# A change to a kernel

A Trainium2 kernel in Tile for eight cores. Each change is traced through the code before it is run; then its result is given, and at the end why.

## The inputs

From the reference program:

~~~python
kernel_name = 'mk_conv_preact_d1_conv_nchw256_269d1e'
_drawn_inputs = setup_float32
def setup_float32(seed: int = 0):
    np.random.seed(seed)
    _w = jnp.asarray
    def _rec_inputs():
        import jax
        import jax.numpy as jnp
        _gk = jax.random.key(0)
        x = -0.0003957 + 1 * jax.random.normal(jax.random.fold_in(_gk, 1), (16, 256, 56, 56), jnp.float32)
        return x
    x = _rec_inputs()
    def _L0_conv_setup():
        import jax, jax.numpy as jnp
        import numpy as np
        from jax import lax
        key = jax.random.key(0)
        k1, k2, k3 = jax.random.split(key, 3)
        N, Cin, H, W = (16, 256, 56, 56)
        K, Cout, ks = (4, 256, 3)
        x = jax.random.normal(k1, (N, Cin, H, W), dtype=jnp.float32)
        weight = jax.random.normal(k2, (K, Cout, Cin, ks, ks), dtype=jnp.float32)
        att_w = jax.random.normal(k3, (K, Cin), dtype=jnp.float32) * 0.02
        att_b = jnp.zeros((K,), dtype=jnp.float32)
        return {'x': x, 'weight': weight, 'att_w': att_w, 'att_b': att_b}
    _L0_conv_all = _L0_conv_setup()
    _L0_conv_in = {k: v for k, v in _L0_conv_all.items() if k in ('weight', 'att_w', 'att_b', )}
    del _L0_conv_all
    return {
        "x": x,
        "L0_conv_weight": _L0_conv_in["weight"],
        "L0_conv_att_w": _L0_conv_in["att_w"],
        "L0_conv_att_b": _L0_conv_in["att_b"],
    }
def setup_float32(seed=0):
    import zlib
    import numpy as np
    out = dict(_drawn_inputs(seed))
    spreads = {'L0_conv_att_b': (0.0, 0.319)}
    factors = {'L0_conv_att_w': 21.764}
    for name, (base, spread) in spreads.items():
        noise = np.random.default_rng([zlib.crc32(name.encode()), seed]).standard_normal(out[name].shape)
        drawn = base * np.exp(spread * noise) if base else spread * noise
        out[name] = jnp.asarray(drawn.astype(out[name].dtype))
    for name, factor in factors.items():
        out[name] = (out[name] * factor).astype(out[name].dtype)
    return out
def setup_inputs():
    return {k: jnp.asarray(v).astype(jnp.bfloat16) for k, v in setup_float32(0).items()}
~~~

## The kernel

This version passes the check below.

~~~python
from concourse import mybir
from concourse.libnrt import PhysicalAddress, logical_to_physical_core_id, get_dma_mask_from_physical
BF = mybir.dt.bfloat16
F32 = mybir.dt.float32
ADD = mybir.AluOpType.add
SUB = mybir.AluOpType.subtract
MUL = mybir.AluOpType.mult
ACTF = mybir.ActivationFunctionType
POOL = mybir.EngineType.Pool
SP = mybir.EngineType.SP
PE = mybir.EngineType.PE
ACT = mybir.EngineType.Activation
DVE = mybir.EngineType.DVE
P = 128
NI = 2
HW = 56
GW = 4 * HW
PITCH = 60
BLOCKS = [(0, 4), (4, 3), (7, 4), (11, 3)]
MAXG = 4
EPS = 1e-5
TAPS = [[1.0, 1.0, 1.0, 1.0, 1.0, 0.0], [0.5, -0.5, 2.0, -2.0], [0.25, 0.25, 4.0, 4.0, 1.0]]
TAP_J = [(0, 6), (1, 5), (1, 6)]
TAP_T = [(0, 6), (6, 10), (10, 15)]
EVAC12, EVAC34 = -8.0 / 15.0, 1.0 / 30.0
def input_shard_spec():
    return {"x": (("core_a", "core_b", "hbm"), None, None, None)}
def kernel(tc, ins, outs):
    nc = tc.nc
    out = outs[0]
    x_d, w_d, aw_d, ab_d = ins["x"], ins["L0_conv_weight"], ins["L0_conv_att_w"], ins["L0_conv_att_b"]
    steps = [(i, c, b, 0, BLOCKS[b][1]) for i in range(NI) for c in range(2) for b in range(4)]
    steps[-1:] = [(1, 1, 3, 0, 2), (1, 1, 3, 2, 1)]
    nsteps = len(steps)
    with (
        tc.sbuf_pool(name="const", bufs=1) as cp,
        tc.sbuf_pool(name="work", bufs=2) as wp,
        tc.psum_pool(name="ps", bufs=4) as pp,
        tc.manual_schedule(engines={PE, ACT, DVE, SP, POOL}),
    ):
        X = [cp.tile([P, 2, HW * HW], BF, name=f"x{i}") for i in range(NI)]
        W = [cp.tile([P, 4, 2, 128 * 9], BF, name=f"w{c}") for c in range(2)]
        V = [cp.tile([P, 6, 2, n, PITCH], BF, name=f"v{b}") for b, (_, n) in enumerate(BLOCKS)]
        U = [cp.tile([P, 6, 6, 128], BF, name=f"u{c}") for c in range(2)]
        D = [cp.tile([P, 15, 32], BF, name=f"d{i}") for i in range(NI)]
        LAND = {4: [cp.tile([P, 7, 4 * GW], BF, name=f"land4{i}") for i in range(3)],
                3: [cp.tile([P, 7, 3 * GW], BF, name=f"land3{i}") for i in range(2)]}
        slots, used, grants = [], {4: [], 3: []}, {}
        for st, (*_, n) in enumerate(steps):
            size = 4 if n == 4 else 3
            ring, users = LAND[size], used[size]
            if len(users) >= len(ring):
                grants[st] = users[-len(ring)]
            slots.append(ring[len(users) % len(ring)])
            users.append(st)
        gsem = {st: nsteps + j for j, st in enumerate(grants)}
        lsem = nsteps + len(grants)
        NQ = 4
        nq = HW * HW // NQ
        def load_x(i):
            for q in range(NQ):
                for h in ((1, 0) if q != 2 else (0, 1)):
                    nc.sync.dma_start(
                        out=X[i][:, h, q * nq:(q + 1) * nq],
                        in_=x_d[i, h * 128:(h + 1) * 128, q * 14:(q + 1) * 14, :].rearrange("c h w -> c (h w)"),
                    )
        def load_w(c):
            for h in range(2):
                for k in range(4):
                    nc.sync.dma_start(
                        out=W[c][k * 32:(k + 1) * 32, :, h, :],
                        in_=w_d[k, c * 128:(c + 1) * 128, h * 128:(h + 1) * 128, :, :].rearrange("(g o) i a b -> o g (i a b)", g=4),
                    )
        load_x(0)
        load_w(0)
        load_w(1)
        load_x(1)
        aw = cp.tile([4, 256], BF, name="aw")
        nc.gpsimd.dma_start(out=aw[:], in_=aw_d[:, :])
        ab = cp.tile([4, 1], BF, name="ab")
        nc.gpsimd.dma_start(out=ab[:], in_=ab_d[:].rearrange("(k o) -> k o", o=1))
        ones = cp.tile([P, P], F32, name="ones")
        nc.vector.memset(ones[:], 1.0)
        dummy = cp.tile([P, 1], F32, name="dummy")
        nc.scalar.activation(out=dummy[:], in_=ones[:, 0:1], func=ACTF.Sigmoid)
        sel = cp.tile([4, P], BF, name="sel")
        nc.gpsimd.memset(sel[:], 1.0)
        nc.gpsimd.affine_select(out=sel[:], in_=sel[:], pattern=[[1, P]], compare_op=mybir.AluOpType.is_ge,
                                fill=0.0, base=0, channel_multiplier=-32)
        nc.gpsimd.affine_select(out=sel[:], in_=sel[:], pattern=[[-1, P]], compare_op=mybir.AluOpType.is_ge,
                                fill=0.0, base=31, channel_multiplier=32)
        blk = cp.tile([P, 32], BF, name="blk")
        nc.gpsimd.memset(blk[:], 0.0)
        for k in range(4):
            nc.gpsimd.affine_select(out=blk[:], in_=blk[:], pattern=[[-1, 32]], compare_op=mybir.AluOpType.not_equal,
                                    fill=1.0, base=-32 * k, channel_multiplier=1)
        gmat = cp.tile([P, P], F32, name="gmat")
        nc.gpsimd.memset(gmat[:], 0.125)
        g3 = gmat[:].rearrange("p (g e) -> p g e", e=8)
        nc.gpsimd.affine_select(out=g3, in_=g3, pattern=[[-8, 16], [0, 8]], compare_op=mybir.AluOpType.is_ge,
                                fill=0.0, base=0, channel_multiplier=1)
        nc.gpsimd.affine_select(out=g3, in_=g3, pattern=[[8, 16], [0, 8]], compare_op=mybir.AluOpType.is_ge,
                                fill=0.0, base=7, channel_multiplier=-1)
        mhalf = cp.tile([P, 2], F32, name="mhalf")
        nc.gpsimd.memset(mhalf[:], -0.5)
        for v in V:
            v4 = v[:].rearrange("p j h g w -> p (j h g) w")
            nc.gpsimd.memset(v4[:, :, 0:2], 0.0)
            nc.gpsimd.memset(v4[:, :, 58:60], 0.0)
        awR = cp.tile([P, 2, P], F32, name="awR")
        abP = cp.tile([P, 1], F32, name="abP")
        mask = cp.tile([P, 15, 32], BF, name="mask")
        def att_consts():
            pst = pp.tile([P, 2, 512], F32, tag="ps", name="pst")
            for h in range(2):
                nc.tensor.matmul(pst[:, 0, h * P:(h + 1) * P], lhsT=aw[:, h * 128:(h + 1) * 128], rhs=sel[:], start=True, stop=True)
            nc.tensor.matmul(pst[:, 0, 2 * P:2 * P + 1], lhsT=sel[:], rhs=ab[:], start=True, stop=True)
            nc.scalar.copy(out=awR[:].rearrange("p h k -> p (h k)"), in_=pst[:, 0, 0:2 * P])
            nc.scalar.copy(out=abP[:], in_=pst[:, 0, 2 * P:2 * P + 1])
        S = {}
        def stat_tiles(i):
            S[i] = dict(
                st6=cp.tile([P, 2, 8, 6], F32, name=f"st6_{i}"), mv=cp.tile([P, 2], F32, name=f"mv{i}"),
                me=cp.tile([P, 2, 2], F32, name=f"me{i}"), g=cp.tile([P, 2, 2], F32, name=f"g{i}"),
                var=cp.tile([P, 2], F32, name=f"var{i}"), sc=cp.tile([P, 2], F32, name=f"sc{i}"),
                bi=cp.tile([P, 2], F32, name=f"bi{i}"), pd=cp.tile([P, 2], F32, name=f"pd{i}"),
                po=cp.tile([P, 2], F32, name=f"po{i}"), att=cp.tile([P, 1], F32, name=f"att{i}"),
                sc4=cp.tile([P, 2], F32, name=f"sc4_{i}"), bi4=cp.tile([P, 2], F32, name=f"bi4_{i}"),
            )
        def stat(i, h, q, n):
            nc.vector.bn_stats(out=S[i]["st6"][:, h, q, :], in_=X[i][:, h, q * n:(q + 1) * n])
        def stat_end(i, h, n):
            t = S[i]
            me = t["me"]
            nc.vector.bn_aggr(out=me[:, :, h], in_=t["st6"][:, h, 0:n, :].rearrange("p a b -> p (a b)"))
            nc.vector.scalar_tensor_tensor(out=me[:, 1, h:h + 1], in0=me[:, 0, h:h + 1], scalar=me[:, 0, h:h + 1],
                                           in1=me[:, 1, h:h + 1], op0=MUL, op1=ADD)
        def stats_first():
            t = S[0]
            acc = cp.tile([P, 2, NQ], F32, name="acc")
            for q in range(NQ - 1):
                xq = X[0][:, 1, q * nq:(q + 1) * nq]
                junk = wp.tile([P, nq], BF, name="junk", bufs=1)
                nc.scalar.activation(out=junk[:], in_=xq, func=ACTF.Copy, scale=1.0 / (HW * HW), accum_out=acc[:, 0, q:q + 1])
                junk = wp.tile([P, nq], BF, name="junk", bufs=1)
                nc.scalar.activation(out=junk[:], in_=xq, func=ACTF.Square, scale=1.0 / HW, accum_out=acc[:, 1, q:q + 1])
            h = nq // 2
            for q in range(6):
                stat(0, 0, q, h)
            for q in range(6, 8):
                stat(0, 1, q, h)
            mv = t["mv"]
            nc.vector.bn_aggr(out=mv[:], in_=t["st6"][:, 1, 6:8, :].rearrange("p a b -> p (a b)"))
            nc.vector.scalar_tensor_tensor(out=mv[:, 1:2], in0=mv[:, 0:1], scalar=mv[:, 0:1], in1=mv[:, 1:2], op0=MUL, op1=ADD)
            nc.vector.tensor_scalar(out=acc[:, :, 3], in0=mv[:], scalar1=1.0 / NQ, scalar2=None, op0=MUL)
            for q in range(6, 8):
                stat(0, 0, q, h)
            stat_end(0, 0, 8)
            nc.vector.tensor_reduce(out=t["me"][:, :, 1:2], in_=acc[:], axis=mybir.AxisListType.X, op=ADD)
        def norm_a(i):
            t = S[i]
            me, g, var = t["me"], t["g"], t["var"]
            psg = pp.tile([P, 2, 512], F32, tag="ps", name="psg")
            nc.tensor.matmul(psg[:, 0, 0:4], lhsT=gmat[:], rhs=me[:].rearrange("p a b -> p (a b)"), start=True, stop=True)
            nc.vector.tensor_copy(out=g[:].rearrange("p a b -> p (a b)"), in_=psg[:, 0, 0:4])
            nc.vector.tensor_tensor(out=var[:], in0=g[:, 0, :], in1=g[:, 0, :], op=MUL)
            nc.vector.tensor_tensor(out=var[:], in0=g[:, 1, :], in1=var[:], op=SUB)
            nc.vector.tensor_scalar(out=var[:], in0=var[:], scalar1=0.0, scalar2=EPS, op0=mybir.AluOpType.max, op1=ADD)
            nc.gpsimd.tensor_tensor(out=t["sc"][:], in0=var[:], in1=mhalf[:], op=mybir.AluOpType.pow)
            nc.vector.tensor_tensor(out=t["pd"][:], in0=me[:, 0, :], in1=g[:, 0, :], op=SUB)
            nc.vector.tensor_tensor(out=t["po"][:], in0=t["pd"][:], in1=t["sc"][:], op=MUL)
            nc.vector.scalar_tensor_tensor(out=t["bi"][:], in0=g[:, 0, :], scalar=-1.0, in1=t["sc"][:], op0=MUL, op1=MUL)
            nc.vector.tensor_scalar(out=t["sc4"][:], in0=t["sc"][:], scalar1=4.0, scalar2=None, op0=MUL)
            nc.vector.tensor_scalar(out=t["bi4"][:], in0=t["bi"][:], scalar1=4.0, scalar2=None, op0=MUL)
        def norm_b(i):
            t = S[i]
            psa = pp.tile([P, 2, 512], F32, tag="ps", name="psa")
            for h in range(2):
                nc.tensor.matmul(psa[:, 0, 0:1], lhsT=awR[:, h, :], rhs=t["po"][:, h:h + 1], start=(h == 0), stop=(h == 1))
            nc.scalar.activation(out=t["att"][:], in_=psa[:, 0, 0:1], func=ACTF.Sigmoid, bias=abP[:])
        def norm_c(i):
            nc.vector.tensor_scalar(out=D[i][:], in0=mask[:], scalar1=S[i]["att"][:], scalar2=None, op0=MUL)
        def agg(i, c):
            for hk in range(6):
                h, kw = divmod(hk, 3)
                ps = pp.tile([P, 2, 512], F32, tag="ps", name="psw")
                for g in range(4):
                    q, o = divmod(g, 2)
                    dst = ps[:, q, 0:384].rearrange("p (j o) -> p j o", j=6)
                    wv = W[c][:, g, h, :].rearrange("p (i t) -> p i t", t=9)
                    for kh in range(3):
                        (j0, j1), (t0, t1) = TAP_J[kh], TAP_T[kh]
                        nc.tensor.matmul(dst[:, j0:j1, o * 32:(o + 1) * 32], lhsT=wv[:, :, kh * 3 + kw], rhs=D[i][:, t0:t1, :],
                                         start=(kh == 0), stop=(kh == 2))
                src = ps[:, :, 0:384].rearrange("p q (j o) -> p q j o", j=6)
                dst = U[c][:, hk].rearrange("p j (q o) -> p q j o", q=2)
                nc.scalar.copy(out=dst, in_=src)
        def xform(i, b):
            g0, n = BLOCKS[b]
            v, x, t = V[b], X[i], S[i]
            xn = wp.tile([P, 2, 4 * MAXG + 4, HW], BF, name="xn")
            lo = 1 if g0 == 0 else 0
            hi = 4 * n + 1 if 4 * (g0 + n) == HW else 4 * n + 2
            if lo:
                nc.vector.memset(xn[:, :, 0, :], 0.0)
            if hi < 4 * n + 2:
                nc.vector.memset(xn[:, :, hi, :], 0.0)
            a = (4 * g0 - 1 + lo) * HW
            x4 = wp.tile([P, 2, MAXG, 3 * HW], BF, name="x4")
            xq = wp.tile([P, 2, MAXG, 3 * HW], BF, name="xq")
            for h in range(2):
                xo = xn[:, h, lo:hi, :].rearrange("p r w -> p (r w)")
                xi = x[:, h, a:a + (hi - lo) * HW]
                if (i, b, h) == (0, 0, 0):
                    nc.vector.tensor_scalar(out=xo, in0=xi, scalar1=t["sc"][:, h:h + 1], scalar2=t["bi"][:, h:h + 1],
                                            op0=MUL, op1=ADD)
                else:
                    nc.scalar.activation(out=xo, in_=xi, func=ACTF.Identity, scale=t["sc"][:, h:h + 1], bias=t["bi"][:, h:h + 1])
            for h in range(2):
                xg = x[:, h, 4 * g0 * HW:4 * (g0 + n) * HW].rearrange("p (g e) -> p g e", e=GW)[:, :, 0:3 * HW]
                if (i, b, h) == (0, 0, 0):
                    nc.vector.tensor_scalar(out=x4[:, h, 0:n, :], in0=xg, scalar1=t["sc4"][:, h:h + 1], scalar2=t["bi4"][:, h:h + 1],
                                            op0=MUL, op1=ADD)
                else:
                    nc.scalar.activation(out=x4[:, h, 0:n, :], in_=xg, func=ACTF.Identity, scale=t["sc4"][:, h:h + 1],
                                         bias=t["bi4"][:, h:h + 1])
            def d(j, rows):
                return xn[:, :, j:j + 4 * n, :].rearrange("p h (g r) w -> p h g (r w)", r=4)[:, :, :, 0:rows * HW]
            nc.vector.tensor_scalar(out=xq[:, :, 0:n, :], in0=d(1, 3), scalar1=0.25, scalar2=None, op0=MUL)
            ta = wp.tile([P, 2 * MAXG, 3, HW], BF, name="ta", bufs=1)
            tb = wp.tile([P, 2 * MAXG, 2, HW], BF, name="tb", bufs=1)
            tcc = wp.tile([P, 2 * MAXG, 2, HW], BF, name="tcc", bufs=1)
            def hg(z):
                return z[:, 0:2 * n].rearrange("p (h g) r w -> p h g (r w)", h=2)
            nc.vector.tensor_tensor(out=hg(ta), in0=d(3, 3), in1=x4[:, :, 0:n, :], op=SUB)
            nc.vector.tensor_tensor(out=hg(tcc), in0=d(3, 2), in1=xq[:, :, 0:n, 0:2 * HW], op=SUB)
            eng = nc.vector if (i, b) == (0, 0) else nc.gpsimd
            eng.tensor_tensor(out=hg(tb), in0=d(0, 2), in1=xq[:, :, 0:n, HW:3 * HW], op=SUB)
            a1, a2, a3 = (ta[:, 0:2 * n, r, :] for r in range(3))
            c1, c2 = (tcc[:, 0:2 * n, r, :] for r in range(2))
            nc.vector.tensor_scalar(out=a1, in0=a1, scalar1=0.5, scalar2=None, op0=MUL)
            nc.vector.tensor_scalar(out=c1, in0=c1, scalar1=2.0, scalar2=None, op0=MUL)
            def o(j):
                return v[:, j].rearrange("p h g w -> p (h g) w")[:, :, 2:58]
            nc.vector.tensor_tensor(out=o(1), in0=a2, in1=a1, op=ADD)
            nc.vector.tensor_tensor(out=o(2), in0=a2, in1=a1, op=SUB)
            nc.vector.tensor_tensor(out=o(3), in0=c2, in1=c1, op=ADD)
            nc.vector.tensor_tensor(out=o(4), in0=c2, in1=c1, op=SUB)
            v05 = v[:, 0:6:5].rearrange("p j h g w -> p j (h g) w")[:, :, :, 2:58]
            eng.tensor_tensor(out=v05, in0=ta[:, 0:2 * n, 1:3, :].rearrange("p g r w -> p r g w"),
                              in1=tb[:, 0:2 * n].rearrange("p g r w -> p r g w"), op=ADD)
        def conv(s):
            i, c, b, gl, n = steps[s]
            v = V[b]
            g0 = BLOCKS[b][0] + gl
            e = n * HW
            m = MAXG * HW
            acc = []
            for pair, scale in (((1, 2), EVAC12), ((3, 4), EVAC34), ((0, 5), 1.0)):
                ps = pp.tile([P, 2, 512], F32, tag="ps", name="psc")
                for q, j in enumerate(pair):
                    for hk in range(6):
                        h, kw = divmod(hk, 3)
                        nc.tensor.matmul(ps[:, q, 0:e], lhsT=U[c][:, hk, j, :], rhs=v[:, j, h, gl:gl + n, 1 + kw:57 + kw],
                                         start=(hk == 0), stop=(hk == 5))
                z = wp.tile([P, 2, m], BF, name=f"z{pair[0]}")
                nc.scalar.mul(out=z[:, :, 0:e], in_=ps[:, :, 0:e], mul=scale)
                acc.append(z)
            st = []
            for z, f in zip(acc, (0.5, 2.0)):
                w = wp.tile([P, 2, m], BF, name=f"st{len(st)}", bufs=1)
                nc.vector.tensor_tensor(out=w[:, 0, 0:e], in0=z[:, 0, 0:e], in1=z[:, 1, 0:e], op=ADD)
                nc.vector.tensor_tensor(out=w[:, 1, 0:e], in0=z[:, 0, 0:e], in1=z[:, 1, 0:e], op=SUB)
                nc.vector.tensor_scalar(out=w[:, 1, 0:e], in0=w[:, 1, 0:e], scalar1=f, scalar2=None, op0=MUL)
                st.append(w)
            q1 = wp.tile([P, 2, m], BF, name="q1", bufs=1)
            nc.vector.tensor_scalar(out=q1[:, :, 0:e], in0=st[0][:, :, 0:e], scalar1=0.25, scalar2=None, op0=MUL)
            q2 = wp.tile([P, 2, m], BF, name="q2", bufs=1)
            nc.vector.tensor_scalar(out=q2[:, :, 0:e], in0=st[1][:, :, 0:e], scalar1=4.0, scalar2=None, op0=MUL)
            r = wp.tile([P, 4, m], BF, name="r")
            nc.vector.tensor_tensor(out=r[:, 0:2, 0:e], in0=st[0][:, :, 0:e], in1=st[1][:, :, 0:e], op=ADD)
            nc.vector.tensor_tensor(out=r[:, 2:4, 0:e], in0=q1[:, :, 0:e], in1=q2[:, :, 0:e], op=ADD)
            nc.vector.tensor_tensor(out=r[:, 0:4:3, 0:e], in0=r[:, 0:4:3, 0:e], in1=acc[2][:, :, 0:e], op=ADD)
            y = wp.tile([P, MAXG, 4, HW], BF, name="y", bufs=4)
            xv = X[i][:, c, 4 * g0 * HW:4 * (g0 + n) * HW].rearrange("p (g r w) -> p r g w", g=n, r=4)
            eng = nc.vector if s == 0 or s >= nsteps - 3 else nc.gpsimd
            eng.tensor_tensor(out=y[:, 0:n].rearrange("p g r w -> p r g w"),
                              in0=r[:, :, 0:e].rearrange("p r (g w) -> p r g w", g=n), in1=xv, op=ADD)
            return y
        def ship(s, y):
            i, c, b, gl, n = steps[s]
            row = 4 * (BLOCKS[b][0] + gl)
            buf = slots[s][:, :, 0:n * GW]
            ysrc = y[:, 0:n].rearrange("p g r w -> p (g r w)")
            for arm in tc.SwitchCoreId([POOL, SP], n=128):
                rank = arm.logical % 8
                base = arm.logical - rank
                phys = [logical_to_physical_core_id(base + r, arm.node_id_4) for r in range(8)]
                if rank == 0:
                    if s == 0:
                        cc.wait_entry_barrier(synchronizes=[])
                    k = sum(bin(get_dma_mask_from_physical(phys[r], phys[0])).count("1") for r in range(1, 8))
                    cc.wait_inc(cc.sems[s], k, acquire=[buf])
                    o = out[:, c * 128:(c + 1) * 128, row:row + 4 * n, :].rearrange("n c h w -> c n (h w)")
                    nc.sync.dma_start(out=o[:, i, :], in_=ysrc)
                    nc.sync.dma_start(out=o[:, 2 + i:16:2, :], in_=buf)
                    for st, before in grants.items():
                        if before + 2 == s:
                            for r in range(1, 8):
                                pa = PhysicalAddress.from_phys(phys[r], node_id=arm.node_id_4)
                                m = get_dma_mask_from_physical(phys[0], phys[r])
                                cc.remote_sem_update(cc.sems[gsem[st]], pid=pa.pnc, routing_id=pa.rid, dma_engine_mask=m & -m,
                                                     release=[slots[st][:]], local_sem=cc.sems[lsem])
                    if s == nsteps - 1:
                        cc.wait_inc(cc.sems[lsem], 7 * len(grants), block_collective=True)
                else:
                    pa = PhysicalAddress.from_phys(phys[0], node_id=arm.node_id_4)
                    m = get_dma_mask_from_physical(phys[rank], phys[0])
                    if s in grants:
                        cc.wait_inc(cc.sems[gsem[s]], 1, acquire_for_writing=[slots[s][:]], block_collective=True)
                    cc.remote_dma(buf[:, rank - 1, :], ysrc, remote_sem=cc.sems[s],
                                  pid=pa.pnc, routing_id=pa.rid, dma_engine_mask=m)
        bufs = [t[:] for ring in LAND.values() for t in ring]
        with tc.collective(replica_groups=[list(range(8))], shared_outs=bufs, sems=lsem + 1) as cc:
            stat_tiles(0)
            stat_tiles(1)
            stats_first()
            att_consts()
            norm_a(0)
            for t, f in enumerate(f for tap in TAPS for f in tap):
                nc.vector.tensor_scalar(out=mask[:, t, :], in0=blk[:], scalar1=f, scalar2=None, op0=MUL)
            norm_b(0)
            norm_c(0)
            xform(0, 0)
            agg(0, 0)
            for s in range(nsteps):
                if s < 3:
                    xform(0, s + 1)
                if 5 <= s <= 8:
                    xform(1, s - 5)
                ship(s, conv(s))
                if s == 0:
                    agg(0, 1)
                if 1 <= s <= 3:
                    for q in range(5 * (s - 1), min(14, 5 * s)):
                        stat(1, q // 7, q % 7, 448)
                if s == 3:
                    stat_end(1, 0, 7)
                    stat_end(1, 1, 7)
                    norm_a(1)
                if s == 4:
                    norm_b(1)
                    norm_c(1)
                if s == 6:
                    agg(1, 0)
                if s == 10:
                    agg(1, 1)
~~~

## The check

Each version is built for the chip and then run in the instruction-level simulator with its race detector on. The run must end, and the outputs must be finite and agree with the reference within bounds. A version can fail by a data race, a semaphore race, a deadlock, NaN or inf, wrong values, a read of memory that it has not written, or a refusal by the build. The simulator fills memory that was never written with NaN and refuses most reads of bytes that still belong to an earlier tile. Tile gives a tile its slot at its first write; tiles of one tag take their slots in the order in which the code first writes them, while other ready work may be reordered; a deadlock over slots is found when the kernel is built. The race detector takes semaphore waits and drains, with what follows from them, as order. Queue order serves between TensorE's matmuls and transposes, except in the row-tile case below; on another engine it does not order a compute instruction's write after an earlier compute instruction's read, whatever the distance. It also counts as data races, when nothing orders them, two engines on one PSUM bank and 32-partition quadrant, reads included; two matmuls from different row tiles of one tiling mode into one bank and quadrant; and two Pool instructions in which different Q7 cores both read or both write the same 16 partitions, the cores being counted from each operand's start partition. A wait on an engine's compute instruction covers its earlier compute instructions. Most reads of SBUF or PSUM bytes last written under another tensor's name are refused, padding included.

## Change 1, to the kernel above

~~~diff
--- before.py
+++ after.py
@@ -29,7 +29,8 @@
     nc = tc.nc
     out = outs[0]
     x_d, w_d, aw_d, ab_d = ins["x"], ins["L0_conv_weight"], ins["L0_conv_att_w"], ins["L0_conv_att_b"]
-    steps = [(i, c, b, 0, BLOCKS[b][1]) for i in range(NI) for c in range(2) for b in range(4)]
+    steps = [(i, c, b, 0, BLOCKS[b][1]) for i in range(NI)
+             for c, b in ((0, 0), (0, 1), (1, 0), (1, 1), (0, 2), (1, 2), (0, 3), (1, 3))]
     steps[-1:] = [(1, 1, 3, 0, 2), (1, 1, 3, 2, 1)]
     nsteps = len(steps)
     with (
@@ -125,7 +126,6 @@
                 var=cp.tile([P, 2], F32, name=f"var{i}"), sc=cp.tile([P, 2], F32, name=f"sc{i}"),
                 bi=cp.tile([P, 2], F32, name=f"bi{i}"), pd=cp.tile([P, 2], F32, name=f"pd{i}"),
                 po=cp.tile([P, 2], F32, name=f"po{i}"), att=cp.tile([P, 1], F32, name=f"att{i}"),
-                sc4=cp.tile([P, 2], F32, name=f"sc4_{i}"), bi4=cp.tile([P, 2], F32, name=f"bi4_{i}"),
             )
         def stat(i, h, q, n):
             nc.vector.bn_stats(out=S[i]["st6"][:, h, q, :], in_=X[i][:, h, q * n:(q + 1) * n])
@@ -135,15 +135,18 @@
             nc.vector.bn_aggr(out=me[:, :, h], in_=t["st6"][:, h, 0:n, :].rearrange("p a b -> p (a b)"))
             nc.vector.scalar_tensor_tensor(out=me[:, 1, h:h + 1], in0=me[:, 0, h:h + 1], scalar=me[:, 0, h:h + 1],
                                            in1=me[:, 1, h:h + 1], op0=MUL, op1=ADD)
+        accs = [cp.tile([P, 2, NQ], F32, name=f"acc{i}") for i in range(NI)]
+        def stat_act(i, q):
+            xq = X[i][:, 1, q * nq:(q + 1) * nq]
+            for k, (f, scale) in enumerate(((ACTF.Copy, 1.0 / (HW * HW)), (ACTF.Square, 1.0 / HW))):
+                junk = wp.tile([P, nq], BF, name="junk", bufs=1)
+                nc.scalar.activation(out=junk[:], in_=xq, func=f, scale=scale, accum_out=accs[i][:, k, q:q + 1])
+        def stat_act_end(i):
+            nc.vector.tensor_reduce(out=S[i]["me"][:, :, 1:2], in_=accs[i][:], axis=mybir.AxisListType.X, op=ADD)
         def stats_first():
             t = S[0]
-            acc = cp.tile([P, 2, NQ], F32, name="acc")
             for q in range(NQ - 1):
-                xq = X[0][:, 1, q * nq:(q + 1) * nq]
-                junk = wp.tile([P, nq], BF, name="junk", bufs=1)
-                nc.scalar.activation(out=junk[:], in_=xq, func=ACTF.Copy, scale=1.0 / (HW * HW), accum_out=acc[:, 0, q:q + 1])
-                junk = wp.tile([P, nq], BF, name="junk", bufs=1)
-                nc.scalar.activation(out=junk[:], in_=xq, func=ACTF.Square, scale=1.0 / HW, accum_out=acc[:, 1, q:q + 1])
+                stat_act(0, q)
             h = nq // 2
             for q in range(6):
                 stat(0, 0, q, h)
@@ -152,11 +155,11 @@
             mv = t["mv"]
             nc.vector.bn_aggr(out=mv[:], in_=t["st6"][:, 1, 6:8, :].rearrange("p a b -> p (a b)"))
             nc.vector.scalar_tensor_tensor(out=mv[:, 1:2], in0=mv[:, 0:1], scalar=mv[:, 0:1], in1=mv[:, 1:2], op0=MUL, op1=ADD)
-            nc.vector.tensor_scalar(out=acc[:, :, 3], in0=mv[:], scalar1=1.0 / NQ, scalar2=None, op0=MUL)
+            nc.vector.tensor_scalar(out=accs[0][:, :, 3], in0=mv[:], scalar1=1.0 / NQ, scalar2=None, op0=MUL)
             for q in range(6, 8):
                 stat(0, 0, q, h)
             stat_end(0, 0, 8)
-            nc.vector.tensor_reduce(out=t["me"][:, :, 1:2], in_=acc[:], axis=mybir.AxisListType.X, op=ADD)
+            stat_act_end(0)
         def norm_a(i):
             t = S[i]
             me, g, var = t["me"], t["g"], t["var"]
@@ -170,8 +173,6 @@
             nc.vector.tensor_tensor(out=t["pd"][:], in0=me[:, 0, :], in1=g[:, 0, :], op=SUB)
             nc.vector.tensor_tensor(out=t["po"][:], in0=t["pd"][:], in1=t["sc"][:], op=MUL)
             nc.vector.scalar_tensor_tensor(out=t["bi"][:], in0=g[:, 0, :], scalar=-1.0, in1=t["sc"][:], op0=MUL, op1=MUL)
-            nc.vector.tensor_scalar(out=t["sc4"][:], in0=t["sc"][:], scalar1=4.0, scalar2=None, op0=MUL)
-            nc.vector.tensor_scalar(out=t["bi4"][:], in0=t["bi"][:], scalar1=4.0, scalar2=None, op0=MUL)
         def norm_b(i):
             t = S[i]
             psa = pp.tile([P, 2, 512], F32, tag="ps", name="psa")
@@ -216,16 +217,9 @@
                                             op0=MUL, op1=ADD)
                 else:
                     nc.scalar.activation(out=xo, in_=xi, func=ACTF.Identity, scale=t["sc"][:, h:h + 1], bias=t["bi"][:, h:h + 1])
-            for h in range(2):
-                xg = x[:, h, 4 * g0 * HW:4 * (g0 + n) * HW].rearrange("p (g e) -> p g e", e=GW)[:, :, 0:3 * HW]
-                if (i, b, h) == (0, 0, 0):
-                    nc.vector.tensor_scalar(out=x4[:, h, 0:n, :], in0=xg, scalar1=t["sc4"][:, h:h + 1], scalar2=t["bi4"][:, h:h + 1],
-                                            op0=MUL, op1=ADD)
-                else:
-                    nc.scalar.activation(out=x4[:, h, 0:n, :], in_=xg, func=ACTF.Identity, scale=t["sc4"][:, h:h + 1],
-                                         bias=t["bi4"][:, h:h + 1])
             def d(j, rows):
                 return xn[:, :, j:j + 4 * n, :].rearrange("p h (g r) w -> p h g (r w)", r=4)[:, :, :, 0:rows * HW]
+            nc.vector.tensor_scalar(out=x4[:, :, 0:n, :], in0=d(1, 3), scalar1=4.0, scalar2=None, op0=MUL)
             nc.vector.tensor_scalar(out=xq[:, :, 0:n, :], in0=d(1, 3), scalar1=0.25, scalar2=None, op0=MUL)
             ta = wp.tile([P, 2 * MAXG, 3, HW], BF, name="ta", bufs=1)
             tb = wp.tile([P, 2 * MAXG, 2, HW], BF, name="tb", bufs=1)
@@ -333,25 +327,21 @@
             norm_c(0)
             xform(0, 0)
             agg(0, 0)
+            after = {
+                0: lambda: (xform(0, 1), agg(0, 1)),
+                1: lambda: (xform(0, 2), stat_act(1, 0)),
+                2: lambda: ([stat(1, 0, q, 448) for q in range(4)], stat_act(1, 1)),
+                3: lambda: (xform(0, 3), stat_act(1, 2)),
+                4: lambda: ([stat(1, 0, q, 448) for q in range(4, 7)], stat_act(1, 3), stat_end(1, 0, 7), stat_act_end(1),
+                            norm_a(1)),
+                5: lambda: (norm_b(1), norm_c(1), xform(1, 0)),
+                6: lambda: (agg(1, 0),),
+                7: lambda: (xform(1, 1),),
+                8: lambda: (agg(1, 1),),
+                9: lambda: (xform(1, 2),),
+                11: lambda: (xform(1, 3),),
+            }
             for s in range(nsteps):
-                if s < 3:
-                    xform(0, s + 1)
-                if 5 <= s <= 8:
-                    xform(1, s - 5)
                 ship(s, conv(s))
-                if s == 0:
-                    agg(0, 1)
-                if 1 <= s <= 3:
-                    for q in range(5 * (s - 1), min(14, 5 * s)):
-                        stat(1, q // 7, q % 7, 448)
-                if s == 3:
-                    stat_end(1, 0, 7)
-                    stat_end(1, 1, 7)
-                    norm_a(1)
-                if s == 4:
-                    norm_b(1)
-                    norm_c(1)
-                if s == 6:
-                    agg(1, 0)
-                if s == 10:
-                    agg(1, 1)
+                if s in after:
+                    after[s]()
~~~

### Trace

1. The hunks in order.
- `steps` now runs (c,b) = (0,0),(0,1),(1,0),(1,1),(0,2),(1,2),(0,3),(1,3) per image. This touches `slots`, `grants`, `gsem`, and the order in which `V`, `U` and `out` are used.
- `sc4`/`bi4` lose their tiles.
- `accs` holds two [P,2,4] F32 tiles, `stat_act` writes them on ACT through `junk`, and `stat_act_end` reduces them into `me[:, :, 1:2]`.
- `stats_first` uses these helpers.
- `norm_a` loses its two x4 scale operations.
- `xform` makes `x4` from `d(1, 3)` with a factor of 4.0 on Vector.
- The main loop becomes `ship(s, conv(s))` followed by `after[s]()`.

2. The step table by hand. BLOCKS lengths are 4,3,4,3. Image 0 gives n = 4,3,4,3,4,4,3,3 for steps 0..7. Image 1 gives the same for 8..15, and `steps[-1:]` turns 15 into n=2 and adds 16 with n=1. So nsteps = 17, and the split still cuts (1,1,3), which is the last entry.

3. Does each conv find its V written? The writes of image 0:
- V0 before the loop, for steps 0 and 2.
- V1 after 0, for 1 and 3.
- V2 after 1, for 4 and 5.
- V3 after 3, for 6 and 7.

For image 1, V0 is written after 5 (read at 8, 10), V1 after 7 (9, 11), V2 after 9 (12, 13) and V3 after 11 (14..16). Each rewrite also follows the last image-0 reader: 2, 3, 5 and 7 respectively. In the code's order every reader is on the right side.

4. Does each conv find its U? U0 comes from `agg(0, 0)` before the loop and is read at 0, 1, 4, 6; `agg(1, 0)` runs after 6 and serves 8, 9, 12, 14. U1 comes after 0 and is read at 2, 3, 5, 7; `agg(1, 1)` runs after 8 and serves 10, 11, 13, 15, 16. D[1] is written by `norm_c(1)` after 5. This closes.

5. Are the statistics of image 1 complete? `stat(1, 0, q, 448)` covers q 0..3 after step 2 and 4..6 after step 4: 7*448 = 3136. `stat_act(1, q)` runs for q = 0,1,2,3 after 1,2,3,4, each over 784 columns, so all eight entries of `accs[1]` are written before `stat_act_end(1)`. Copy scaled by 1/3136 sums to the mean; Square with scale 1/56 sums to the mean square. `stat_end(1, 0, 7)` fills h=0. For image 0, entries 0..2 come from ACT and `accs[0][:, :, 3]` from Vector. Nothing is left unwritten.

6. Is the new `x4` legal and equal? `d(1, 3)` is xn rows 4g+1..4g+3, that is, image rows 4g0+4g..+2, the same three rows that `xg` took. For b=0, xn row 1 is image row 0, since row 0 is the zero pad. The largest row read is 1+4(n-1)+2 = 4n-1, below `hi`, so every row is written. The operands have the same shape as the adjoining `xq` operation, in bf16 SBUF. xn is rounded first, and multiplying by 4 is exact in bf16. The subtraction `d(3,3) - x4` thus works on the rounded value consistently. No reader of `sc4` or `bi4` remains.

7. Now the landing rings under the new order. Ring 4 has three slots and users 0,2,4,5,8,10,12,13. Its grants are 5←0, 8←2, 10←4, 12←5, 13←8. Ring 3 has two slots and users 1,3,6,7,9,11,14,15,16. `users[-len(ring)]` gives 6←1, 7←3, 9←6, 11←7, 14←9, 15←11. At st=16 users ends in 14, 15, so 16←14. That is 12 grants in all.

8. When does core 0 give each grant? `if before + 2 == s`:
- 5 at 2, 8 at 4, 10 at 6, 12 at 7, 13 at 10.
- 6 at 3, 7 at 5, 9 at 8, 11 at 9, 14 at 11, 15 at 13.
- 16 at s = 16.

Eleven come at a step before the one that needs them. The last comes at the very step it serves. Under the old order users ended 13, 15 at st=16, so the grant 16←13 left at step 15; the alternation of sizes had kept `before + 2` below the granted step.

9. Does the grant for 16 leave before core 0 needs the data of 16? In `ship(16)` of rank 0 the order is: `cc.wait_inc(cc.sems[s], k, acquire=[buf])`, the two `dma_start` on SP, and only then the grants loop with `cc.remote_sem_update(cc.sems[gsem[st]], ...)`. On ranks 1..7 the line `cc.wait_inc(cc.sems[gsem[s]], 1, acquire_for_writing=[slots[s][:]], ...)` stands before `cc.remote_dma(..., remote_sem=cc.sems[s])`. So core 0 waits for sems[16] to reach k, which only the senders' DMAs raise, and the senders wait for gsem[16], which only core 0's later update raises.

10. Could scheduling move the update ahead of the wait? `tc.manual_schedule` lists SP and POOL, the engines of the switch, so code order stands there. Data dependence forbids the move too: 16 is the ninth user of ring 3 and 14 the seventh, both on `LAND[3][0]`. Thus `release=[slots[st][:]]` with st=16 covers exactly the `buf` that step 16 acquires and then reads by DMA. The release has to follow that read, which follows the wait. The cycle is closed on every schedule.

11. Remaining places. `lsem` waits for 7*12 = 84 after the same step, so it is not reached either. `junk` with one buffer has only ACT writers and no reader. PSUM tag `ps` still has four slots and is first written in code order by PE; each tile is evacuated by ACT or Vector work placed before any later blocking need. Psum evacuation of `psa` and `psg` keeps its order: `norm_a(1)` after 4, `norm_b(1)` after 5. Nothing here fails earlier.

12. Weighing: arithmetic, producers and consumers and operands close, and no race is found. The grant of step 16 is certain to be too late, since its predecessor in the ring is now step 14 and its release falls in step 16 behind the wait that needs it. The forecast is a deadlock, whether met as a cycle in the build or as a stop in the simulator.

Verdict before the run: it deadlocks (chance of passing: 3 in 100).

### Result

The version deadlocked.

~~~text
concourse.bass_interp.DeadlockException: Deadlock detected!
 Core 2 deadlocked waiting for Sem97 (barrier_Pool_Activation_PE_DVE_SP_release), sem=0 is_ge 1 in instruction I-20377
 Core 2 deadlocked waiting for Sem97 (barrier_Pool_Activation_PE_DVE_SP_release), sem=0 is_ge 1 in instruction I-20375
~~~

## Trying a fix

Step 9 of the trace found this fault. Core 2 is one of the granted senders; its two printed waits, for Sem97 at 0 against 1, likely stand behind its Pool wait for grant 16. That grant must leave core 0 at step 15, after step 14's read.

~~~diff
--- before.py
+++ after.py
@@ -300,5 +300,5 @@
                     nc.sync.dma_start(out=o[:, 2 + i:16:2, :], in_=buf)
                     for st, before in grants.items():
-                        if before + 2 == s:
+                        if min(before + 2, st - 1) == s:
                             for r in range(1, 8):
                                 pa = PhysicalAddress.from_phys(phys[r], node_id=arm.node_id_4)
~~~

Grant 16 now leaves at step 15 and waits only for core 0's read of step 14, whose own grant left at step 11, so the cycle opens. The other eleven grants keep their steps, and all twelve are still sent, so lsem still reaches 84. Core 0's Pool waits earlier at the tail, but the additions from step 14 on run on Vector. A second fault hidden by the stop is the main risk. Chance of passing: 88 in 100.

The patched version passed the check.

The run confirms that the cycle is open and that no second fault stood behind it; the patched version was not run on a chip. The patch cures the fault. It gives up one step of slack on that grant alone. "must leave core 0 at step 15" is too strict: step 14 behind its read, or step 16 ahead of the `acquire=[buf]` line, would also serve. No other printed place needs mending.

## Why change 1 failed

A release is ordered behind the declared reads of its slot, so a grant sent behind the read of the step it serves waits for data that it alone admits. The offset 2 in `if before + 2 == s` is safe only where successive users of a slot lie at least 3 steps apart. The alternating sizes gave that, 16←13 included. A chip would hang too, because the wait is circular by construction; not run.

The trace in hindsight. Steps 7 to 10 decided it. Step 9 is false in "core 0 waits for sems[16] to reach k" as a wait standing ahead of the update; by default `cc.wait_inc` holds no engine, and later accesses to `buf` wait. Step 10 supplies the true link, the release behind the DMA read of the same `LAND[3][0]`; its "code order stands there" would not suffice alone. Its word "exactly" is false: `slots[st][:]` is the whole tile, while `buf` at step 16 is only the first `GW` columns of each of its seven parts; the overlap is what links them. The recounts hold: 12 grants, 7*12 = 84, old grant 16←13 at 15, V and U readers as listed. The forecast left open whether the cycle shows in the build or in the run; the build went through and the simulator stopped. The trace named no second fault, and the patched version showed none.

To carry over. When a reordering of steps changes how ring slots are reused, list for every grant the step that sends it and the step that needs it, and check that the send comes at an earlier step or, within the same step, ahead of the acquire and the reads of the slot, the last split steps included.
